# A change to a kernel

A Trainium2 kernel in raw Bass. Each change is traced through the code before it is run; then its result is given, and at the end why.

## The inputs

From the reference program:

~~~python
kernel_name = 'mk_xattn_seq_d2_seqx_r8_39a634'
~~~

The reference program's inputs, by name, type and shape:

~~~text
x: float32 [16, 64, 256]
ctx_2048: float32 [16, 64, 256]
mask_BxS2_bf1: bool [16, 64]
L0_xattn_w_qk: float32 [64, 64]
L0_xattn_w_v: float32 [64, 64]
L0_xattn_b_v: float32 [64]
L0_xattn_w_t: float32 [64, 64]
L0_xattn_b_t: float32 [64]
L1_xattn_ln1_w: float32 [256]
L1_xattn_ln1_b: float32 [256]
L1_xattn_q_w: float32 [256, 256]
L1_xattn_q_b: float32 [256]
L1_xattn_k_w: float32 [256, 256]
L1_xattn_k_b: float32 [256]
L1_xattn_v_w: float32 [256, 256]
L1_xattn_v_b: float32 [256]
L1_xattn_cproj_w: float32 [256, 256]
L1_xattn_cproj_b: float32 [256]
L1_xattn_ln2_w: float32 [256]
L1_xattn_ln2_b: float32 [256]
L1_xattn_fc_w: float32 [256, 1024]
L1_xattn_fc_b: float32 [1024]
L1_xattn_proj_w: float32 [1024, 256]
L1_xattn_proj_b: float32 [256]
~~~

## The kernel

This version passes the check below.

~~~python
from contextlib import ExitStack
import concourse.bass as bass
from concourse import mybir
F32 = mybir.dt.float32
F32R = mybir.dt.float32r
U8 = mybir.dt.uint8
ALU = mybir.AluOpType
ACT = mybir.ActivationFunctionType
AX = mybir.AxisListType
P = 128
BANK = 512
EXP_LN_SET = 6
FLOAT_MIN = -3.4028234663852886e38
LN_EPS = 1e-5
COLSUM_EPS = 1e-7
LN1_W, LN1_B, Q_B, K_B, V_B, LN2_W, LN2_B = range(0, 14, 2)
FC_B = 14
L0_BV, L0_BT = 22, 23
VEC_ROWS = 24
def xattn_two_layers(nc, A, out):
    B, C, D = A["x"].shape
    H = 16
    HD = D // H
    FF = A["L1_xattn_fc_w"].shape[1]
    N = B // 2
    HALVES = 2
    NH = N // HALVES
    TOK = NH * P
    G = D // P
    J = P // (2 * HD)
    HP = G * J
    M = FF // P
    SCALE = float(HD) ** -0.5
    W = 2 * BANK
    WPARTS = 2 * G * FF // W
    with ExitStack() as ctx:
        def sb(name, shape, dt=F32):
            return ctx.enter_context(nc.sbuf_tensor(name, shape, dt))
        def sem(name):
            return ctx.enter_context(nc.semaphore(name))
        wqk = sb("wqk", [P, C])
        wv0 = sb("wv0", [P, C])
        wt0 = sb("wt0", [P, C])
        gram = sb("gram", [P, P])
        wtT = sb("wtT", [P, P])
        wtvT = sb("wtvT", [P, P])
        bv_cols = sb("bv_cols", [P, P])
        wtbv = sb("wtbv", [P, P])
        ident = sb("ident", [P, P])
        ones = sb("ones", [P, P])
        vec0_rows = sb("vec0_rows", [VEC_ROWS - L0_BV, P])
        vec_rows = sb("vec_rows", [L0_BV, P])
        vec = sb("vec", [P, VEC_ROWS])
        parity = sb("parity", [P, 2])
        half_power = sb("half_power", [P, 1])
        wq = sb("wq", [P, G, D])
        wk = sb("wk", [P, G, D])
        wv = sb("wv", [P, G, D])
        wc = sb("wc", [P, G, D])
        wstage = sb("wstage", [P, W])
        wfc = [sb("wfc_hi", [P, G, FF], F32R), sb("wfc_lo", [P, G, FF], F32R)]
        wpj = [sb("wpj_hi", [P, M, D], F32R), sb("wpj_lo", [P, M, D], F32R)]
        cproj_b = sb("cproj_b", [P, D])
        proj_b = sb("proj_b", [P, D])
        mask8 = sb("mask8", [P, N, C], U8)
        maskadd = sb("maskadd", [P, N, C])
        rows = sb("rows", [P, N, D])
        ys = sb("ys", [P, N, D])
        ctxT = sb("ctxT", [P, G, TOK])
        keys = sb("keys", [P, G, 2, N * P])
        vals = sb("vals", [P, N, 2, HP, 2 * HD])
        gx = sb("gx", [P, 2, D])
        uext = sb("uext", [P, 2, 2, 3 * C])
        us = sb("us", [P, 2, 2, 2, P])
        att = sb("att", [P, 2, 2, 2, D])
        nmax = sb("nmax", [P, 2, 2, 2])
        rsum = sb("rsum", [P, 2, 2, 2])
        rinv = sb("rinv", [P, 2, 2, 2])
        csln = sb("csln", [P, D])
        csinv = sb("csinv", [P, D])
        mixn = sb("mixn", [P, D])
        rin = sb("rin", [P, 2, D])
        rout = sb("rout", [P, D])
        stats = sb("stats", [P, 6])
        mv = sb("mv", [P, 2, 2])
        vareps = sb("vareps", [P, 1])
        rstd = sb("rstd", [P, 1])
        xn = sb("xn", [P, 2, D])
        x1T = sb("x1T", [P, G, TOK])
        queries = sb("queries", [P, G, N * P])
        probs = sb("probs", [P, 2, G * BANK])
        smax = sb("smax", [P, H])
        psums = sb("psums", [P, 2, H])
        pinv = sb("pinv", [P, 2, H])
        prT = sb("prT", [P, HP, P])
        hdT = sb("hdT", [P, G, P])
        hn = sb("hn", [P, 2, D])
        hidf = sb("hidf", [P, G, P])
        hidT = [sb("hidT_hi", [P, G, N * P], F32R), sb("hidT_lo", [P, G, N * P], F32R)]
        act_ff = ys[:, 0:4, :].rearrange("p (k a) d -> p k (a d)", k=2)
        ff = [sb("ff_hi", [P, M, TOK], F32R), sb("ff_lo", [P, M, TOK], F32R)]
        psum = ctx.enter_context(nc.psum_tensor("psum", [P, 8, BANK], F32))
        PROJ0, ENERGY, MIX, WTX, TURN, FILL = 0, 1, 3, 5, 6, 7
        MLP_BANKS = [4, 5, 4, 5]
        SETUP_WT, SETUP_GRAM, SETUP_WTV, SETUP_VEC0, SETUP_WTBV, SETUP_VEC = 6, 5, 3, 4, 4, 6
        PROBST, HEADS = 4, 6
        wt_loaded, wqk_loaded, wv0_loaded = sem("wt_loaded"), sem("wqk_loaded"), sem("wv0_loaded")
        vec0_loaded, vec_loaded = sem("vec0_loaded"), sem("vec_loaded")
        x_loaded = [sem(f"x_loaded{i}") for i in range(3)]
        y_loaded = [sem(f"y_loaded{i}") for i in range(3)]
        w_loaded = {k: sem("w_loaded_" + k) for k in ("k", "v", "q", "c", "part", "cb", "pb", "mask")}
        diag_zeroed, ones_ready, ident_ready, zeros_ready = map(sem, ("diag_zeroed", "ones_ready", "ident_ready",
                                                                      "zeros_ready"))
        vec0_turned, vec0_ready, vec_turned, vec_ready, wt_turned, wt_ready = map(sem, (
            "vec0_turned", "vec0_ready", "vec_turned", "vec_ready", "wt_turned", "wt_ready"))
        bv_ready, gram_made, gram_ready, wtv_made, wtv_ready, wtbv_made, wtbv_ready = map(sem, (
            "bv_ready", "gram_made", "gram_ready", "wtv_made", "wtv_ready", "wtbv_made", "wtbv_ready"))
        mask_ready, parity_ready, stored = map(sem, ("mask_ready", "parity_ready", "stored"))
        S = {k: sem(k) for k in (
            "part_hi part_lo ctx_turned ctx_ready keys_made keys_ready values_made values_ready "
            "proj_made proj_ready energy_made energy_max energy_exp rowsum_inv scaled_u mixed wtx_made colsum_ln "
            "colsum_inv mix_normed relu_in relu_out x1_ready x1_stats x1_meanvar x1_vareps x1_rstd x1_normed x1_turned "
            "x1t_ready queries_made queries_ready x1_plus_bias scores_made scores_masked scores_max scores_shifted "
            "probs_exp probs_sum probs_inv probs_ready probs_turned probst_ready heads_made heads_ready attn_made "
            "hidden_ready hid_stats hid_meanvar hid_vareps hid_rstd hid_normed hid_turned hidf_ready hid_hi hid_lo "
            "hid_plus_bias fc_made gelu_ready ff_hi ff_lo mlp_made out_ready").split()}
        def wait(eng, name, count):
            if count > 0:
                eng.wait_ge(S[name], count)
        def bank(n):
            return psum[:, n, :]
        def halfbank(n, k):
            return psum[:, n, k * D:(k + 1) * D]
        def col(i):
            return vec[:, i:i + 1]
        def pairs(t, a, b):
            return t[2 * a:2 * b].rearrange("(n e) c m -> (e c) n m", e=2)
        LOADS = [(0, 1), (1, NH), (NH, N)]
        def landed(eng, sems, n):
            for (a, b), s in zip(LOADS, sems):
                if a <= n < b:
                    eng.wait_ge(s, 16)
        scores_ps = psum[:, 0:J, 0:G * P]
        probsT_ps = psum[:, PROBST:PROBST + 2, :].rearrange("p a (b t) -> p (a b) t", t=P)
        AT = N + 1
        STEPS = range(-1, AT + N + 3)
        UNITS = [(kind, h, i) for h in range(HALVES) for kind in ("ctx", "keys", "values") for i in range(2)]
        FILL_A = {-1: 0, 0: 1, 1: 3, 2: 5, 3: 6, 4: 8, 5: 9, 6: 10, 7: 11}
        FILL_B = {0: 2, 1: 4, 3: 7}
        QUERIES = {7: 0, 11: 1}
        WARM_UP = 6
        SPLIT = {1: 0, 2: 1, 4: 2, 6: 3}
        MLP = {AT + 7: [("fc", 0), ("fc", 1)], AT + 7.3: [("fc", 2), ("fc", 3)], AT + 8: [("fc", 4), ("fc", 5)],
               AT + 8.3: [("fc", 6), ("fc", 7)], AT + 9: [("pj", 0), ("pj", 1)], AT + 9.3: [],
               AT + 10: [("pj", 2), ("pj", 3)], AT + 10.3: []}
        def units(at, t):
            return [UNITS[at[t]]] if t in at else []
        block = ctx.enter_context(nc.Block())
        def load_vec(eng, layer, name, at, done):
            v = A[f"L{layer}_xattn_" + name]
            if layer == 0:
                dst = vec0_rows[at - L0_BV:at - L0_BV + 1, :].rearrange("r (e c) -> r e c", e=2)
                src = v.rearrange("(r o c) -> r o c", r=1, o=1).broadcast_to([1, 2, C])
            else:
                dst, src = vec_rows[at:at + v.shape[0] // P, :], v.rearrange("(r p) -> r p", p=P)
            eng.dma_start(dst, src).then_inc(done, 16)
        def load_twice(eng, name, w, done):
            src = A["L0_xattn_" + name].rearrange("(o c) m -> o c m", o=1).broadcast_to([2, C, C])
            eng.dma_start(w[:], src).then_inc(done, 16)
        def load_weight(eng, name, w, s):
            eng.dma_start(w[:], A["L1_xattn_" + name].rearrange("(g p) n -> p g n", p=P)).then_inc(w_loaded[s], 16)
        def load_pairs(eng, name, dst, sems, i):
            a, b = LOADS[i]
            eng.dma_start(dst[:, a:b, :], pairs(A[name], a, b)).then_inc(sems[i], 16)
        @block.sync
        def _(sp):
            load_twice(sp, "w_t", wt0, wt_loaded)
            load_twice(sp, "w_v", wv0, wv0_loaded)
            load_pairs(sp, "x", rows, x_loaded, 0)
            load_pairs(sp, "x", rows, x_loaded, 1)
            load_weight(sp, "k_w", wk, "k")
            for name, at in (("ln1_w", LN1_W), ("ln1_b", LN1_B), ("q_b", Q_B), ("k_b", K_B), ("v_b", V_B),
                             ("ln2_w", LN2_W), ("ln2_b", LN2_B), ("fc_b", FC_B)):
                load_vec(sp, 1, name, at, vec_loaded)
            load_weight(sp, "v_w", wv, "v")
            load_pairs(sp, "ctx_2048", ys, y_loaded, 2)
            load_pairs(sp, "x", rows, x_loaded, 2)
            load_weight(sp, "q_w", wq, "q")
            load_weight(sp, "cproj_w", wc, "c")
            fc = A["L1_xattn_fc_w"].rearrange("(g p) n -> g p n", p=P)
            pj = A["L1_xattn_proj_w"].rearrange("(a m p) n -> a p m n", p=P, m=W // D)
            for c in range(WPARTS):
                wait(sp, "part_lo", c)
                if c < G:
                    sp.dma_start(wstage[:], fc[c]).then_inc(w_loaded["part"], 16)
                else:
                    sp.dma_start(wstage[:].rearrange("p (m n) -> p m n", n=D), pj[c - G]
                                 ).then_inc(w_loaded["part"], 16)
            for n in range(N):
                wait(sp, "out_ready", n + 1)
                sp.dma_start(pairs(out, n, n + 1), rows[:, n:n + 1, :]).then_inc(stored, 16)
            sp.wait_ge(stored, N * 16)
        @block.gpsimd
        def _(pool):
            pool.memset(ones[:], 1.0).then_inc(ones_ready, 1)
            pool.wait_ge(ones_ready, 1)
            pool.affine_select(out=ident[:], in_=ones[:], compare_op=ALU.is_equal, fill=0.0, base=0,
                               pattern=[[-1, P]], channel_multiplier=1).then_inc(ident_ready, 1)
            load_vec(pool, 0, "b_v", L0_BV, vec0_loaded)
            load_vec(pool, 0, "b_t", L0_BT, vec0_loaded)
            pool.memset(half_power[:], -0.5).then_inc(zeros_ready, 1)
            pool.memset(uext[:], 1.0).then_inc(zeros_ready, 1)
            pool.memset(vals[:], 0.0).then_inc(zeros_ready, 1)
            for e in range(2):
                src = A["mask_BxS2_bf1"].rearrange("(n e) k -> e n k", e=2)[e:e + 1].broadcast_to([C, N, C])
                pool.dma_start(mask8[e * C:(e + 1) * C, :, :], src).then_inc(w_loaded["mask"], 16)
            pool.wait_ge(zeros_ready, 3)
            def inverse_std(name, n, meanvar):
                wait(pool, name + "_meanvar", n + 1)
                pool.tensor_scalar(vareps[:], meanvar[:, n % 2, 1:2], LN_EPS, 1.0, ALU.add,
                                   ALU.mult).then_inc(S[name + "_vareps"], 1)
                wait(pool, name + "_vareps", n + 1)
                pool.tensor_tensor(rstd[:], vareps[:], half_power[:], ALU.pow).then_inc(S[name + "_rstd"], 1)
                wait(pool, name + "_rstd", n + 1)
            for t in STEPS:
                n = t - 2
                if 0 <= n < N:
                    wait(pool, "relu_out", n + 1)
                    pool.tensor_tensor(rows[:, n, :], rows[:, n, :], rout[:], ALU.add).then_inc(S["x1_ready"], 1)
                n = t
                if 0 <= n < N:
                    for e in range(2):
                        wait(pool, "rowsum_inv", 2 * n + e + 1)
                        wait(pool, "mixed", 2 * (n - 2) + e + 1)
                        for j in range(2):
                            pool.tensor_scalar(us[:, n % 2, e, j, :], uext[:, n % 2, j, e * C:e * C + P],
                                               rinv[:, n % 2, e, j:j + 1], 1.0, ALU.mult,
                                               ALU.mult).then_inc(S["scaled_u"], 1)
                if t == 0:
                    for name, w, s in (("cproj_b", cproj_b, "cb"), ("proj_b", proj_b, "pb")):
                        src = A["L1_xattn_" + name].rearrange("(o d) -> o d", o=1).broadcast_to([P, D])
                        pool.dma_start(w[:], src).then_inc(w_loaded[s], 16)
                n = t - 2
                if 0 <= n < N:
                    inverse_std("x1", n, mv)
                    wait(pool, "x1_turned", n - 1)
                    pool.tensor_scalar(xn[:, n % 2, :], rows[:, n, :], mv[:, n % 2, 0:1], rstd[:, 0:1], ALU.subtract,
                                       ALU.mult).then_inc(S["x1_normed"], 1)
                    if n == 0:
                        pool.wait_ge(w_loaded["cb"], 16)
                        pool.wait_ge(w_loaded["pb"], 16)
                    wait(pool, "x1_normed", n + 1)
                    pool.tensor_tensor(rows[:, n, :], rows[:, n, :], cproj_b[:], ALU.add).then_inc(S["x1_plus_bias"], 1)
                if t in SPLIT:
                    c = SPLIT[t]
                    wait(pool, "part_hi", c + 1)
                    hi, lo = (wfc, wpj)[c // G]
                    k = c % G
                    hi, lo = (x[:, k, :] if c < G else x[:, k * (W // D):(k + 1) * (W // D), :] for x in (hi, lo))
                    src = wstage[:] if c < G else wstage[:].rearrange("p (m n) -> p m n", n=D)
                    pool.tensor_tensor(lo, src, hi.bitcast(F32), ALU.subtract).then_inc(S["part_lo"], 1)
                n = t - AT - 2
                if 0 <= n < N:
                    inverse_std("hid", n, mv)
                    wait(pool, "hid_turned", n - 1)
                    pool.tensor_scalar(hn[:, n % 2, :], rows[:, n, :], mv[:, n % 2, 0:1], rstd[:, 0:1], ALU.subtract,
                                       ALU.mult).then_inc(S["hid_normed"], 1)
                    wait(pool, "hid_normed", n + 1)
                    pool.tensor_tensor(rows[:, n, :], rows[:, n, :], proj_b[:], ALU.add).then_inc(S["hid_plus_bias"], 1)
                n = t - AT - 3
                if 0 <= n < N:
                    wait(pool, "hid_hi", n + 1)
                    cols = slice(n * P, (n + 1) * P)
                    pool.tensor_tensor(hidT[1][:, :, cols], hidf[:], hidT[0][:, :, cols].bitcast(F32),
                                       ALU.subtract).then_inc(S["hid_lo"], 1)
                n = t - AT + 1
                if 0 <= n < N:
                    wait(pool, "probs_inv", n + 1)
                    heads = probs[:, n % 2, :].rearrange("p (h k) -> p h k", h=H)
                    pool.tensor_tensor(heads, heads, pinv[:, n % 2, :].unsqueeze(2).broadcast_to([P, H, C]),
                                       ALU.mult).then_inc(S["probs_ready"], 1)
        def gelu(act, h, unit):
            k = M * h + unit[1]
            wait(act, "fc_made", k + 1)
            wait(act, "ff_lo", k - 1)
            act.activation(act_ff[:, k % 2, :], bank(k % 4), ACT.Gelu_apprx_tanh,
                           bias=col(FC_B + unit[1])).then_inc(S["gelu_ready"], 1)
        @block.scalar
        def _(act):
            load_twice(act, "w_qk", wqk, wqk_loaded)
            load_pairs(act, "ctx_2048", ys, y_loaded, 0)
            load_pairs(act, "ctx_2048", ys, y_loaded, 1)
            def identity(dst, src, bias, scale, done):
                act.activation(dst, src, ACT.Identity, bias=bias, scale=scale).then_inc(S[done], 1)
            def fill(unit):
                kind, h, i = unit
                if kind == "ctx":
                    wait(act, "ctx_turned", 2 * h + i + 1)
                    wait(act, "values_made", 2 * h)
                    act.copy(ctxT[:, :, 2 * i * P:2 * (i + 1) * P].rearrange("p g (a t) -> p a g t", a=2),
                             bank(FILL).rearrange("p (a g t) -> p a g t", a=2, g=G)).then_inc(S["ctx_ready"], 1)
                if kind == "values":
                    wait(act, "values_made", 2 * h + i + 1)
                    if h == i == 0:
                        act.wait_ge(zeros_ready, 3)
                    for a in range(2):
                        n = NH * h + 2 * i + a
                        for e in range(2):
                            src = psum[e * C:(e + 1) * C, FILL, a * D:(a + 1) * D].rearrange(
                                "p (i b d) -> p i b d", b=2, d=HD)
                            for b in range(2):
                                act.copy(vals[b * C:(b + 1) * C, n, e, :, b * HD:(b + 1) * HD],
                                         src[:, :, b, :]).then_inc(S["values_ready"], 1)
            def energy_exp(n, e):
                wait(act, "energy_max", 2 * n + e + 1)
                wait(act, "mixed", 2 * (n - 2) + e + 1)
                for j in range(2):
                    act.activation(att[:, n % 2, e, j, :], halfbank(ENERGY + e, j), ACT.Exp,
                                   bias=nmax[:, n % 2, e, j:j + 1],
                                   accum_out=rsum[:, n % 2, e, j:j + 1]).then_inc(S["energy_exp"], 1)
            act.add_instruction(mybir.InstLoadActFuncSet(name=nc.get_next_instruction_name(),
                                                         act_func_set_id=EXP_LN_SET, ins=[], outs=[]))
            for t in STEPS:
                if 0 <= t < N:
                    energy_exp(t, 0)
                n = t - 2
                if 0 <= n < N:
                    wait(act, "relu_in", n + 1)
                    wait(act, "x1_ready", n)
                    if n == 0:
                        act.wait_ge(vec0_ready, 1)
                    act.activation(rout[:], rin[:, n % 2, :], ACT.Relu, bias=col(L0_BT)).then_inc(S["relu_out"], 1)
                if 0 <= t < N:
                    energy_exp(t, 1)
                for u in units(FILL_A, t):
                    fill(u)
                n = t - 1
                if 0 <= n < N:
                    wait(act, "wtx_made", n + 1)
                    for e in range(2):
                        act.activation(csln[e * C:(e + 1) * C, :],
                                       psum[(1 - e) * C:(2 - e) * C, MIX + n % 2, e * D:(e + 1) * D], ACT.Ln,
                                       bias=COLSUM_EPS).then_inc(S["colsum_ln"], 1)
                    wait(act, "colsum_ln", 2 * n + 2)
                    wait(act, "mix_normed", 2 * n)
                    act.activation(csinv[:], csln[:], ACT.Exp, scale=-1.0).then_inc(S["colsum_inv"], 1)
                for u in units(FILL_B, t):
                    fill(u)
                if t in QUERIES:
                    for g in range(G):
                        wait(act, "queries_made", G * QUERIES[t] + g + 1)
                        identity(queries[:, g, QUERIES[t] * TOK:(QUERIES[t] + 1) * TOK], bank(FILL), col(Q_B + g), 1.0,
                                 "queries_ready")
                n = t - 3
                if 0 <= n < N:
                    wait(act, "x1_turned", n + 1)
                    wait(act, "queries_made", G * (n // NH))
                    if n == 0:
                        act.wait_ge(vec_ready, 1)
                    for g in range(G):
                        identity(x1T[:, g, (n % NH) * P:(n % NH + 1) * P], psum[:, TURN, g * P:(g + 1) * P],
                                 col(LN1_B + g), col(LN1_W + g), "x1t_ready")
                n = t - AT - 3
                if 0 <= n < N:
                    wait(act, "hid_turned", n + 1)
                    wait(act, "hid_lo", n)
                    for g in range(G):
                        identity(hidf[:, g, :], psum[:, FILL, g * P:(g + 1) * P], col(LN2_B + g), col(LN2_W + g),
                                 "hidf_ready")
                for u in MLP.get(t, []):
                    gelu(act, 0, u) if u[0] == "fc" else None
                n = t - AT - 1
                if 0 <= n < N:
                    wait(act, "heads_made", n + 1)
                    for g in range(G):
                        identity(hdT[:, g, :], psum[:, HEADS, g * P:(g + 1) * P], col(V_B + g), 1.0, "heads_ready")
                for u in MLP.get(t + 0.3, []):
                    gelu(act, 0, u) if u[0] == "fc" else None
                n = t - AT + 1
                if 0 <= n < N:
                    wait(act, "scores_shifted", n + 1)
                    act.activation(probs[:, n % 2, :], probs[:, n % 2, :], ACT.Exp,
                                   scale=SCALE).then_inc(S["probs_exp"], 1)
                n = t - AT
                if 0 <= n < N:
                    wait(act, "probs_turned", n + 1)
                    act.copy(prT[:, 0:HP // 2, :].rearrange("p a t -> p (a t)"), bank(PROBST)
                             ).then_inc(S["probst_ready"], 1)
            for m in range(M):
                gelu(act, 1, ("fc", m))
        @block.vector
        def _(dve):
            for w in (wtT, gram, wtvT):
                ins = dve.memset(w[:], 0.0)
            ins.then_inc(diag_zeroed, 1)
            dve.wait_ge(ident_ready, 1)
            dve.tensor_reduce(parity[:], ident[:].rearrange("p (j a d) -> p a j d", a=2, d=HD), AX.XY,
                              ALU.add).then_inc(parity_ready, 1)
            dve.wait_ge(diag_zeroed, 1)
            def diagonal(dst, b, done):
                for e in range(2):
                    r = slice(e * C, (e + 1) * C)
                    dve.tensor_copy(dst[r, r], psum[r, b, 0:C]).then_inc(done, 1)
            dve.wait_ge(wt_turned, 1)
            diagonal(wtT, SETUP_WT, wt_ready)
            dve.wait_ge(gram_made, 1)
            diagonal(gram, SETUP_GRAM, gram_ready)
            dve.wait_ge(vec0_turned, 1)
            dve.tensor_copy(vec[:, L0_BV:VEC_ROWS], psum[:, SETUP_VEC0, 0:VEC_ROWS - L0_BV]).then_inc(vec0_ready, 1)
            dve.wait_ge(wtv_made, 1)
            diagonal(wtvT, SETUP_WTV, wtv_ready)
            dve.wait_ge(vec0_ready, 1)
            dve.tensor_scalar(bv_cols[:], ones[:], col(L0_BV), None, ALU.mult).then_inc(bv_ready, 1)
            def fill(unit):
                kind, h, g = unit
                if kind == "keys":
                    if h == g == 0:
                        dve.wait_ge(parity_ready, 1)
                        dve.wait_ge(vec_turned, 1)
                        dve.tensor_copy(vec[:, 0:L0_BV], psum[:, SETUP_VEC, 0:L0_BV]).then_inc(vec_ready, 1)
                        dve.wait_ge(vec_ready, 1)
                    wait(dve, "keys_made", 2 * h + g + 1)
                    for a in range(2):
                        dve.tensor_scalar(keys[:, g, a, h * TOK:(h + 1) * TOK], bank(FILL), col(K_B + g),
                                          parity[:, a:a + 1], ALU.add, ALU.mult).then_inc(S["keys_ready"], 1)
            def mean_var(name, n):
                dve.bn_stats(stats[:], rows[:, n, :]).then_inc(S[name + "_stats"], 1)
                wait(dve, name + "_stats", n + 1)
                dve.bn_aggr(mv[:, n % 2, :], stats[:]).then_inc(S[name + "_meanvar"], 1)
            def split_ff(h, m):
                k = M * h + m
                wait(dve, "gelu_ready", k + 1)
                wait(dve, "mlp_made", NH * h)
                dve.tensor_copy(ff[0][:, m, :], act_ff[:, k % 2, :]).then_inc(S["ff_hi"], 1)
                wait(dve, "ff_hi", k + 1)
                dve.tensor_tensor(ff[1][:, m, :], act_ff[:, k % 2, :], ff[0][:, m, :].bitcast(F32),
                                  ALU.subtract).then_inc(S["ff_lo"], 1)
            def result(h, i):
                n = NH * h + i
                wait(dve, "mlp_made", n + 1)
                wait(dve, "hid_plus_bias", n + 1)
                dve.tensor_tensor(rows[:, n, :], halfbank(MLP_BANKS[i], 0), rows[:, n, :],
                                  ALU.add).then_inc(S["out_ready"], 1)
            def mlp_unit(h, unit):
                (split_ff if unit[0] == "fc" else result)(h, unit[1])
            for t in STEPS:
                n = t
                if 0 <= n < N:
                    for e in range(2):
                        wait(dve, "energy_made", 2 * n + e + 1)
                        wait(dve, "energy_exp", 2 * (2 * (n - 2) + e + 1))
                        dve.tensor_reduce(nmax[:, n % 2, e, :], bank(ENERGY + e).rearrange("p (j m) -> p j m", j=2),
                                          AX.X, ALU.max, negate=True).then_inc(S["energy_max"], 1)
                n = t + 1
                if 0 <= n < N:
                    wait(dve, "proj_made", n + 1)
                    dve.tensor_copy(gx[:, n % 2, :], halfbank(PROJ0, 0)).then_inc(S["proj_ready"], 1)
                    wait(dve, "scaled_u", 4 * (n - 1))
                    if n == 0:
                        dve.wait_ge(wtbv_made, 1)
                        dve.tensor_copy(wtbv[:], psum[:, SETUP_WTBV, 0:P]).then_inc(wtbv_ready, 1)
                        dve.wait_ge(wtbv_ready, 1)
                        dve.wait_ge(zeros_ready, 3)
                    dst = uext[:, n % 2, :, :].rearrange("p j (b c) -> p j b c", b=3)[:, :, 0:3:2, :]
                    dve.tensor_tensor(dst, halfbank(PROJ0, 1).rearrange("p (j b c) -> p j b c", j=2, b=2),
                                      wtbv[:].rearrange("p (b c) -> p b c", b=2).unsqueeze(1)
                                      .broadcast_to([P, 2, 2, C]), ALU.add).then_inc(S["proj_ready"], 1)
                n = t
                if 0 <= n < N:
                    for e in range(2):
                        wait(dve, "energy_exp", 2 * (2 * n + e + 1))
                        wait(dve, "scaled_u", 4 * (n - 1))
                        dve.reciprocal(rinv[:, n % 2, e, :], rsum[:, n % 2, e, :]).then_inc(S["rowsum_inv"], 1)
                for u in units(FILL_A, t):
                    fill(u)
                n = t - 2
                if 0 <= n < N:
                    wait(dve, "x1_ready", n + 1)
                    mean_var("x1", n)
                if t in SPLIT:
                    c = SPLIT[t]
                    dve.wait_ge(w_loaded["part"], 16 * (c + 1))
                    k = c % G
                    hi = wfc[0][:, k, :] if c < G else wpj[0][:, k * (W // D):(k + 1) * (W // D), :]
                    src = wstage[:] if c < G else wstage[:].rearrange("p (m n) -> p m n", n=D)
                    dve.tensor_copy(hi, src).then_inc(S["part_hi"], 1)
                for u in units(FILL_B, t):
                    fill(u)
                if t == 5:
                    dve.wait_ge(w_loaded["mask"], 32)
                    dve.tensor_scalar(maskadd[:], mask8[:], -1.0, -FLOAT_MIN, ALU.add,
                                      ALU.mult).then_inc(mask_ready, 1)
                n = t - 1
                if 0 <= n < N:
                    wait(dve, "colsum_inv", n + 1)
                    for e in range(2):
                        dve.tensor_tensor(mixn[e * C:(e + 1) * C, :],
                                          psum[e * C:(e + 1) * C, MIX + n % 2, e * D:(e + 1) * D],
                                          csinv[e * C:(e + 1) * C, :], ALU.mult).then_inc(S["mix_normed"], 1)
                    wait(dve, "mix_normed", 2 * n + 2)
                    wait(dve, "relu_out", n - 1)
                    dve.tensor_tensor(rin[:, n % 2, :], halfbank(WTX, 0), mixn[:],
                                      ALU.subtract).then_inc(S["relu_in"], 1)
                n = t - AT - 2
                if 0 <= n < N:
                    wait(dve, "attn_made", n + 1)
                    wait(dve, "x1_plus_bias", n + 1)
                    dve.tensor_tensor(rows[:, n, :], halfbank(HEADS, 0), rows[:, n, :],
                                      ALU.add).then_inc(S["hidden_ready"], 1)
                    wait(dve, "hidden_ready", n + 1)
                    mean_var("hid", n)
                n = t - AT - 3
                if 0 <= n < N:
                    wait(dve, "hidf_ready", 2 * n + 2)
                    dve.tensor_copy(hidT[0][:, :, n * P:(n + 1) * P], hidf[:]).then_inc(S["hid_hi"], 1)
                for u in MLP.get(t, []):
                    mlp_unit(0, u)
                n = t - AT + 1
                s = n % 2
                if 0 <= n < N:
                    def heads():
                        return probs[:, s, :].rearrange("p (h k) -> p h k", h=H)
                    wait(dve, "scores_made", n + 1)
                    if n == 0:
                        dve.wait_ge(mask_ready, 1)
                    wait(dve, "probs_turned", n - 1)
                    dve.tensor_tensor(probs[:, s, :].rearrange("p (j i k) -> p j i k", j=J, k=C),
                                      scores_ps.rearrange("p j (i k) -> p j i k", k=C),
                                      maskadd[:, n:n + 1, :].unsqueeze(1).broadcast_to([P, J, H // J, C]),
                                      ALU.add).then_inc(S["scores_masked"], 1)
                    wait(dve, "scores_masked", n + 1)
                    dve.tensor_reduce(smax[:], heads(), AX.X, ALU.max).then_inc(S["scores_max"], 1)
                    wait(dve, "scores_max", n + 1)
                    dve.tensor_tensor(heads(), heads(), smax[:].unsqueeze(2).broadcast_to([P, H, C]),
                                      ALU.subtract).then_inc(S["scores_shifted"], 1)
                    wait(dve, "probs_exp", n + 1)
                    dve.tensor_reduce(psums[:, s, :], heads(), AX.X, ALU.add).then_inc(S["probs_sum"], 1)
                    wait(dve, "probs_sum", n + 1)
                    wait(dve, "probs_ready", n - 1)
                    dve.reciprocal(pinv[:, s, :], psums[:, s, :]).then_inc(S["probs_inv"], 1)
                for u in MLP.get(t + 0.3, []):
                    mlp_unit(0, u)
                n = t - AT
                if 0 <= n < N:
                    wait(dve, "probs_turned", n + 1)
                    dve.tensor_copy(prT[:, HP // 2:HP, :].rearrange("p a t -> p (a t)"), bank(PROBST + 1)
                                    ).then_inc(S["probst_ready"], 1)
            for m in range(M):
                mlp_unit(1, ("fc", m))
            for i in range(NH):
                mlp_unit(1, ("pj", i))
        @block.tensor
        def _(pe):
            def mm(dst, lhsT, rhs, start=True, stop=True):
                return pe.matmul(dst, lhsT, rhs, start=start, stop=stop)
            pe.wait_ge(ones_ready, 1)
            for _ in range(WARM_UP):
                mm(psum[:, ENERGY, 0:P], ones[:], ones[:])
            pe.wait_ge(ident_ready, 1)
            pe.wait_ge(wt_loaded, 16)
            for r in (slice(0, C), slice(C, P)):
                ins = mm(psum[r, SETUP_WT, 0:C], wt0[r, :], ident[r, r])
            ins.then_inc(wt_turned, 1)
            pe.wait_ge(wqk_loaded, 16)
            for r in (slice(0, C), slice(C, P)):
                ins = mm(psum[r, SETUP_GRAM, 0:C], wqk[r, :], wqk[r, :])
            ins.then_inc(gram_made, 1)
            pe.wait_ge(vec0_loaded, 2 * 16)
            pe.transpose(psum[:, SETUP_VEC0, 0:VEC_ROWS - L0_BV], vec0_rows[:],
                         ident[0:VEC_ROWS - L0_BV, 0:VEC_ROWS - L0_BV]).then_inc(vec0_turned, 1)
            pe.wait_ge(wv0_loaded, 16)
            pe.wait_ge(wt_ready, 2)
            for r in (slice(0, C), slice(C, P)):
                ins = mm(psum[r, SETUP_WTV, 0:C], wv0[r, :], wtT[r, r])
            ins.then_inc(wtv_made, 1)
            def free_fill(i):
                if i > 0:
                    kind, h, k = UNITS[i - 1]
                    wait(pe, *{"ctx": ("ctx_ready", 2 * h + k + 1), "keys": ("keys_ready", 2 * (2 * h + k + 1)),
                               "values": ("values_ready", 8 * (2 * h + k + 1))}[kind])
            def fill(i):
                kind, h, k = UNITS[i]
                free_fill(i)
                if kind == "ctx":
                    for a in range(2):
                        n = NH * h + 2 * k + a
                        landed(pe, y_loaded, n)
                        for g in range(G):
                            ins = pe.transpose(psum[:, FILL, a * D + g * P:a * D + (g + 1) * P],
                                               ys[:, n, g * P:(g + 1) * P], ident[:])
                    ins.then_inc(S["ctx_turned"], 1)
                if kind == "keys":
                    pe.wait_ge(w_loaded["k"], 16)
                    wait(pe, "ctx_ready", 2 * (h + 1))
                    for c in range(G):
                        ins = mm(bank(FILL), wk[:, c, k * P:(k + 1) * P], ctxT[:, c, :], c == 0, c == G - 1)
                    ins.then_inc(S["keys_made"], 1)
                if kind == "values":
                    pe.wait_ge(w_loaded["v"], 16)
                    for a in range(2):
                        tok = slice((2 * k + a) * P, (2 * k + a + 1) * P)
                        for c in range(G):
                            ins = mm(halfbank(FILL, a), ctxT[:, c, tok], wv[:, c, :], c == 0, c == G - 1)
                    ins.then_inc(S["values_made"], 1)
            def mlp_unit(h, unit):
                kind, i = unit
                if kind == "fc":
                    k = M * h + i
                    if k < 4:
                        wait(pe, "scores_masked", N)
                    wait(pe, "gelu_ready", k - 3)
                    wait(pe, "hid_lo", NH * (h + 1))
                    if k == 0:
                        wait(pe, "part_lo", WPARTS)
                    for c in range(G):
                        for a, b in ((0, 0), (0, 1), (1, 0)):
                            ins = mm(bank(k % 4), wfc[a][:, c, i * P:(i + 1) * P],
                                     hidT[b][:, c, h * TOK:(h + 1) * TOK], c == 0 and a + b == 0,
                                     c == G - 1 and (a, b) == (1, 0))
                    ins.then_inc(S["fc_made"], 1)
                else:
                    b0 = MLP_BANKS[i]
                    wait(pe, "probst_ready", 2 * N)
                    wait(pe, "out_ready", NH * h + i - 1)
                    for m in range(M):
                        if i == 0:
                            wait(pe, "ff_lo", M * h + m + 1)
                        for a, b in ((0, 0), (0, 1), (1, 0)):
                            ins = mm(halfbank(b0, 0), ff[a][:, m, i * P:(i + 1) * P], wpj[b][:, m, :],
                                     m == 0 and a + b == 0, m == M - 1 and (a, b) == (1, 0))
                    ins.then_inc(S["mlp_made"], 1)
            for t in STEPS:
                n = t
                if 0 <= n < N:
                    for e in range(2):
                        wait(pe, "proj_ready", 2 * n + 1)
                        wait(pe, "energy_exp", 2 * (2 * (n - 1) + e + 1))
                        landed(pe, y_loaded, n)
                        r = slice(e * C, (e + 1) * C)
                        for j in range(2):
                            ins = mm(halfbank(ENERGY + e, j), ys[r, n, j * P:(j + 1) * P], gx[r, n % 2, :])
                        ins.then_inc(S["energy_made"], 1)
                n = t + 1
                if 0 <= n < N:
                    if n == 0:
                        pe.wait_ge(gram_ready, 2)
                    landed(pe, x_loaded, n)
                    wait(pe, "proj_ready", 2 * n)
                    mm(halfbank(PROJ0, 0), gram[:], rows[:, n, :])
                    if n == 0:
                        pe.wait_ge(wtv_ready, 2)
                    for j in range(2):
                        ins = mm(psum[:, PROJ0, D + j * P:D + (j + 1) * P], rows[:, n, j * P:(j + 1) * P], wtvT[:])
                    ins.then_inc(S["proj_made"], 1)
                    if n == 0:
                        pe.wait_ge(bv_ready, 1)
                        mm(psum[:, SETUP_WTBV, 0:P], bv_cols[:], wtT[:]).then_inc(wtbv_made, 1)
                if t == 0:
                    pe.wait_ge(vec_loaded, 8 * 16)
                    pe.transpose(psum[:, SETUP_VEC, 0:L0_BV], vec_rows[:],
                                 ident[0:L0_BV, 0:L0_BV]).then_inc(vec_turned, 1)
                if t in FILL_A:
                    fill(FILL_A[t])
                n = t - 1
                if 0 <= n < N:
                    for e in range(2):
                        wait(pe, "scaled_u", 2 * (2 * n + e + 1))
                        wait(pe, "mix_normed", 2 * (n - 1))
                        for j in range(2):
                            ins = mm(halfbank(MIX + n % 2, e), us[:, n % 2, e, j, :], att[:, n % 2, e, j, :], j == 0,
                                     j == 1)
                        ins.then_inc(S["mixed"], 1)
                    wait(pe, "relu_in", n)
                    mm(halfbank(WTX, 0), wtT[:], rows[:, n, :]).then_inc(S["wtx_made"], 1)
                if t in FILL_B:
                    fill(FILL_B[t])
                n = t - 3
                if 0 <= n < N:
                    wait(pe, "x1_normed", n + 1)
                    wait(pe, "x1t_ready", 2 * n)
                    for g in range(G):
                        ins = pe.transpose(psum[:, TURN, g * P:(g + 1) * P], xn[:, n % 2, g * P:(g + 1) * P], ident[:])
                    ins.then_inc(S["x1_turned"], 1)
                if t in QUERIES:
                    h = QUERIES[t]
                    if h == 0:
                        pe.wait_ge(w_loaded["q"], 16)
                    wait(pe, "values_ready", 8 * 4)
                    wait(pe, "x1t_ready", 2 * NH * (h + 1))
                    for g in range(G):
                        wait(pe, "queries_ready", G * h + g)
                        for c in range(G):
                            ins = mm(bank(FILL), wq[:, c, g * P:(g + 1) * P], x1T[:, c, :], c == 0, c == G - 1)
                        ins.then_inc(S["queries_made"], 1)
                n = t - AT - 3
                if 0 <= n < N:
                    wait(pe, "hid_normed", n + 1)
                    wait(pe, "queries_ready", 2 * G)
                    wait(pe, "hidf_ready", 2 * n)
                    for g in range(G):
                        ins = pe.transpose(psum[:, FILL, g * P:(g + 1) * P], hn[:, n % 2, g * P:(g + 1) * P], ident[:])
                    ins.then_inc(S["hid_turned"], 1)
                n = t - AT + 1
                if 0 <= n < N:
                    if n == 0:
                        wait(pe, "energy_exp", 4 * N)
                        wait(pe, "mix_normed", 2 * (N - 1))
                    wait(pe, "queries_ready", G * (n // NH + 1))
                    wait(pe, "keys_ready", 4 * (n // NH + 1))
                    wait(pe, "scores_masked", n)
                    for g in range(G):
                        for e in range(2):
                            k = slice(n * P + e * C, n * P + (e + 1) * C)
                            for j in range(J):
                                r = slice(32 * j, 32 * (j + 1))
                                ins = mm(scores_ps[e * C:(e + 1) * C, j, g * P:(g + 1) * P], queries[r, g, k],
                                         keys[r, g, :, k])
                    ins.then_inc(S["scores_made"], 1)
                for u in MLP.get(t, []):
                    mlp_unit(0, u)
                n = t - AT - 1
                if 0 <= n < N:
                    wait(pe, "probst_ready", 2 * (n + 1))
                    wait(pe, "values_ready", 8 * 4)
                    wait(pe, "x1t_ready", 2 * N)
                    wait(pe, "hidden_ready", n)
                    for e in range(2):
                        for g in range(G):
                            for j in range(J):
                                ins = mm(psum[32 * j:32 * (j + 1), HEADS, g * P + e * C:g * P + (e + 1) * C],
                                         vals[:, n, e, g * J + j, :], prT[:, j * G + g, e * C:(e + 1) * C])
                    ins.then_inc(S["heads_made"], 1)
                for u in MLP.get(t + 0.3, []):
                    mlp_unit(0, u)
                n = t - AT
                if 0 <= n < N:
                    if n == 0:
                        wait(pe, "relu_in", N)
                    wait(pe, "probs_ready", n + 1)
                    wait(pe, "probst_ready", 2 * n)
                    for i in range(HP):
                        ins = pe.transpose(probsT_ps[:, i, :], probs[:, n % 2, i * P:(i + 1) * P], ident[:])
                    ins.then_inc(S["probs_turned"], 1)
                n = t - AT - 1
                if 0 <= n < N:
                    if n == 0:
                        pe.wait_ge(w_loaded["c"], 16)
                    wait(pe, "heads_ready", 2 * (n + 1))
                    for c in range(G):
                        ins = mm(halfbank(HEADS, 0), hdT[:, c, :], wc[:, c, :], c == 0, c == G - 1)
                    ins.then_inc(S["attn_made"], 1)
            for m in range(M):
                mlp_unit(1, ("fc", m))
            for i in range(NH):
                mlp_unit(1, ("pj", i))
_OUT = ((16, 64, 256), "float32")
def kernel(**inputs):
    import numpy as _np
    import concourse.bacc as _bacc
    from concourse import mybir as _mybir
    from concourse.bass_utils import run_bass_kernel_spmd as _run
    nc = _bacc.Bacc("TRN2", target_bir_lowering=False, num_devices=1)
    arrays, aps = {}, {}
    for name, a in inputs.items():
        a = _np.ascontiguousarray(a)
        if a.dtype == _np.bool_:
            a = a.view(_np.uint8)
        arrays[f"in_{name}_dram"] = a
        aps[name] = nc.dram_tensor(f"in_{name}_dram", a.shape, _mybir.dt.from_np(a.dtype), kind="ExternalInput").ap()
    out = nc.dram_tensor("out_0_dram", _OUT[0], _mybir.dt.from_np(_np.dtype(_OUT[1])), kind="ExternalOutput").ap()
    xattn_two_layers(nc, aps, out)
    r = _run(nc, [arrays], core_ids=[0])
    return r.results[0]["out_0_dram"]
~~~

## The check

Each version is built for the chip and then run in the instruction-level simulator with its race detector on. The run must end, and the outputs must be finite and agree with the reference within bounds. A version can fail by a data race, a semaphore race, a deadlock, NaN or inf, wrong values, a read of memory that it has not written, or a refusal by the build. The simulator fills memory that was never written with NaN and refuses most reads of bytes that still belong to an earlier tile.

## Change 1, to the kernel above

~~~diff
--- before.py
+++ after.py
@@ -52,6 +52,7 @@
         vec_rows = sb("vec_rows", [L0_BV, P])
         vec = sb("vec", [P, VEC_ROWS])
         parity = sb("parity", [P, 2])
+        keys_b = sb("keys_b", [P, G, 2])
         half_power = sb("half_power", [P, 1])
         wq = sb("wq", [P, G, D])
         wk = sb("wk", [P, G, D])
@@ -115,7 +116,8 @@
             "vec0_turned", "vec0_ready", "vec_turned", "vec_ready", "wt_turned", "wt_ready"))
         bv_ready, gram_made, gram_ready, wtv_made, wtv_ready, wtbv_made, wtbv_ready = map(sem, (
             "bv_ready", "gram_made", "gram_ready", "wtv_made", "wtv_ready", "wtbv_made", "wtbv_ready"))
-        mask_ready, parity_ready, stored = map(sem, ("mask_ready", "parity_ready", "stored"))
+        mask_ready, parity_ready, keys_b_ready, stored = map(sem, ("mask_ready", "parity_ready", "keys_b_ready",
+                                                                   "stored"))
         S = {k: sem(k) for k in (
             "part_hi part_lo ctx_turned ctx_ready keys_made keys_ready values_made values_ready "
             "proj_made proj_ready energy_made energy_max energy_exp rowsum_inv scaled_u mixed wtx_made colsum_ln "
@@ -145,9 +147,10 @@
         AT = N + 1
         STEPS = range(-1, AT + N + 3)
         UNITS = [(kind, h, i) for h in range(HALVES) for kind in ("ctx", "keys", "values") for i in range(2)]
-        FILL_A = {-1: 0, 0: 1, 1: 3, 2: 5, 3: 6, 4: 8, 5: 9, 6: 10, 7: 11}
-        FILL_B = {0: 2, 1: 4, 3: 7}
+        FILL_A = {-1: 0, 0: 1, 1: 3, 2: 5, 4: 6, 6: 7, 8: 8, 9: 9, 10: 10, 11: 11}
+        FILL_B = {0: 2, 1: 4}
         QUERIES = {7: 0, 11: 1}
+        UNITS_BEFORE = [sum(x <= t for x in list(FILL_A) + list(FILL_B)) for t in QUERIES]
         WARM_UP = 6
         SPLIT = {1: 0, 2: 1, 4: 2, 6: 3}
         MLP = {AT + 7: [("fc", 0), ("fc", 1)], AT + 7.3: [("fc", 2), ("fc", 3)], AT + 8: [("fc", 4), ("fc", 5)],
@@ -299,6 +302,13 @@
                     wait(act, "values_made", 2 * h)
                     act.copy(ctxT[:, :, 2 * i * P:2 * (i + 1) * P].rearrange("p g (a t) -> p a g t", a=2),
                              bank(FILL).rearrange("p (a g t) -> p a g t", a=2, g=G)).then_inc(S["ctx_ready"], 1)
+                if kind == "keys":
+                    wait(act, "keys_made", 2 * h + i + 1)
+                    if h == i == 0:
+                        act.wait_ge(keys_b_ready, G)
+                    for a in range(2):
+                        identity(keys[:, i, a, h * TOK:(h + 1) * TOK], bank(FILL), keys_b[:, i, a:a + 1],
+                                 parity[:, a:a + 1], "keys_ready")
                 if kind == "values":
                     wait(act, "values_made", 2 * h + i + 1)
                     if h == i == 0:
@@ -376,16 +386,16 @@
                         identity(hdT[:, g, :], psum[:, HEADS, g * P:(g + 1) * P], col(V_B + g), 1.0, "heads_ready")
                 for u in MLP.get(t + 0.3, []):
                     gelu(act, 0, u) if u[0] == "fc" else None
+                n = t - AT
+                if 0 <= n < N:
+                    wait(act, "probs_turned", n + 1)
+                    act.copy(prT[:, 0:HP // 2, :].rearrange("p a t -> p (a t)"), bank(PROBST)
+                             ).then_inc(S["probst_ready"], 1)
                 n = t - AT + 1
                 if 0 <= n < N:
                     wait(act, "scores_shifted", n + 1)
                     act.activation(probs[:, n % 2, :], probs[:, n % 2, :], ACT.Exp,
                                    scale=SCALE).then_inc(S["probs_exp"], 1)
-                n = t - AT
-                if 0 <= n < N:
-                    wait(act, "probs_turned", n + 1)
-                    act.copy(prT[:, 0:HP // 2, :].rearrange("p a t -> p (a t)"), bank(PROBST)
-                             ).then_inc(S["probst_ready"], 1)
             for m in range(M):
                 gelu(act, 1, ("fc", m))
         @block.vector
@@ -411,18 +421,6 @@
             diagonal(wtvT, SETUP_WTV, wtv_ready)
             dve.wait_ge(vec0_ready, 1)
             dve.tensor_scalar(bv_cols[:], ones[:], col(L0_BV), None, ALU.mult).then_inc(bv_ready, 1)
-            def fill(unit):
-                kind, h, g = unit
-                if kind == "keys":
-                    if h == g == 0:
-                        dve.wait_ge(parity_ready, 1)
-                        dve.wait_ge(vec_turned, 1)
-                        dve.tensor_copy(vec[:, 0:L0_BV], psum[:, SETUP_VEC, 0:L0_BV]).then_inc(vec_ready, 1)
-                        dve.wait_ge(vec_ready, 1)
-                    wait(dve, "keys_made", 2 * h + g + 1)
-                    for a in range(2):
-                        dve.tensor_scalar(keys[:, g, a, h * TOK:(h + 1) * TOK], bank(FILL), col(K_B + g),
-                                          parity[:, a:a + 1], ALU.add, ALU.mult).then_inc(S["keys_ready"], 1)
             def mean_var(name, n):
                 dve.bn_stats(stats[:], rows[:, n, :]).then_inc(S[name + "_stats"], 1)
                 wait(dve, name + "_stats", n + 1)
@@ -471,8 +469,14 @@
                         wait(dve, "energy_exp", 2 * (2 * n + e + 1))
                         wait(dve, "scaled_u", 4 * (n - 1))
                         dve.reciprocal(rinv[:, n % 2, e, :], rsum[:, n % 2, e, :]).then_inc(S["rowsum_inv"], 1)
-                for u in units(FILL_A, t):
-                    fill(u)
+                if t == 0:
+                    dve.wait_ge(vec_turned, 1)
+                    dve.tensor_copy(vec[:, 0:L0_BV], psum[:, SETUP_VEC, 0:L0_BV]).then_inc(vec_ready, 1)
+                    dve.wait_ge(parity_ready, 1)
+                    dve.wait_ge(vec_ready, 1)
+                    for g in range(G):
+                        dve.tensor_scalar(keys_b[:, g, :], parity[:], col(K_B + g), None,
+                                          ALU.mult).then_inc(keys_b_ready, 1)
                 n = t - 2
                 if 0 <= n < N:
                     wait(dve, "x1_ready", n + 1)
@@ -484,8 +488,6 @@
                     hi = wfc[0][:, k, :] if c < G else wpj[0][:, k * (W // D):(k + 1) * (W // D), :]
                     src = wstage[:] if c < G else wstage[:].rearrange("p (m n) -> p m n", n=D)
                     dve.tensor_copy(hi, src).then_inc(S["part_hi"], 1)
-                for u in units(FILL_B, t):
-                    fill(u)
                 if t == 5:
                     dve.wait_ge(w_loaded["mask"], 32)
                     dve.tensor_scalar(maskadd[:], mask8[:], -1.0, -FLOAT_MIN, ALU.add,
@@ -515,6 +517,11 @@
                     dve.tensor_copy(hidT[0][:, :, n * P:(n + 1) * P], hidf[:]).then_inc(S["hid_hi"], 1)
                 for u in MLP.get(t, []):
                     mlp_unit(0, u)
+                def second_half_of_turned_probs(n):
+                    if 0 <= n < N:
+                        wait(dve, "probs_turned", n + 1)
+                        dve.tensor_copy(prT[:, HP // 2:HP, :].rearrange("p a t -> p (a t)"), bank(PROBST + 1)
+                                        ).then_inc(S["probst_ready"], 1)
                 n = t - AT + 1
                 s = n % 2
                 if 0 <= n < N:
@@ -533,18 +540,16 @@
                     wait(dve, "scores_max", n + 1)
                     dve.tensor_tensor(heads(), heads(), smax[:].unsqueeze(2).broadcast_to([P, H, C]),
                                       ALU.subtract).then_inc(S["scores_shifted"], 1)
+                    second_half_of_turned_probs(n - 1)
                     wait(dve, "probs_exp", n + 1)
                     dve.tensor_reduce(psums[:, s, :], heads(), AX.X, ALU.add).then_inc(S["probs_sum"], 1)
                     wait(dve, "probs_sum", n + 1)
                     wait(dve, "probs_ready", n - 1)
                     dve.reciprocal(pinv[:, s, :], psums[:, s, :]).then_inc(S["probs_inv"], 1)
+                if n == N:
+                    second_half_of_turned_probs(n - 1)
                 for u in MLP.get(t + 0.3, []):
                     mlp_unit(0, u)
-                n = t - AT
-                if 0 <= n < N:
-                    wait(dve, "probs_turned", n + 1)
-                    dve.tensor_copy(prT[:, HP // 2:HP, :].rearrange("p a t -> p (a t)"), bank(PROBST + 1)
-                                    ).then_inc(S["probst_ready"], 1)
             for m in range(M):
                 mlp_unit(1, ("fc", m))
             for i in range(NH):
@@ -581,6 +586,8 @@
             def fill(i):
                 kind, h, k = UNITS[i]
                 free_fill(i)
+                if i == UNITS_BEFORE[0]:
+                    wait(pe, "queries_ready", G)
                 if kind == "ctx":
                     for a in range(2):
                         n = NH * h + 2 * k + a
@@ -685,7 +692,7 @@
                     h = QUERIES[t]
                     if h == 0:
                         pe.wait_ge(w_loaded["q"], 16)
-                    wait(pe, "values_ready", 8 * 4)
+                    free_fill(UNITS_BEFORE[h])
                     wait(pe, "x1t_ready", 2 * NH * (h + 1))
                     for g in range(G):
                         wait(pe, "queries_ready", G * h + g)
@@ -721,7 +728,7 @@
                 n = t - AT - 1
                 if 0 <= n < N:
                     wait(pe, "probst_ready", 2 * (n + 1))
-                    wait(pe, "values_ready", 8 * 4)
+                    wait(pe, "values_ready", 8 * (n // 2 + 1))
                     wait(pe, "x1t_ready", 2 * N)
                     wait(pe, "hidden_ready", n)
                     for e in range(2):
~~~

### Trace

1. Hunks in order.
 - `keys_b` [P,2,2] F32 in SBUF, and the semaphore `keys_b_ready`.
 - `FILL_A`/`FILL_B` rescheduled; `UNITS_BEFORE` added (bank FILL=7).
 - ACT `fill` gains "keys"; DVE `fill` and both its calls go.
 - ACT copies turned probs (bank 4) before the next Exp.
 - DVE gains a t==0 block: vec copy from bank 6, then `keys_b`.
 - DVE's bank 5 copy moves inside the scores block, plus an `n == N` tail.
 - PE: `queries_ready` wait in `fill`; `free_fill` replaces a `values_ready` wait; the heads' `values_ready` count is relaxed.

2. Constants: N=8, NH=4, TOK=512, G=2, J=4, HP=8, AT=9, steps -1..19. `SPLIT` runs to part 3 and MLP to fc 7, so WPARTS=4, FF=1024, M=8.

3. Does `keys_b` fit? Bytes per partition before the change:
 - Setup: 768 (wqk, wv0, wt0) + 3584 (seven 512 B squares) + 1024 (vec rows) + 108 (vec, parity, half_power) = 5484.
 - Weights: 8192 + 4096 + 16384 + 16384, biases 2048, masks 2560: 55148.
 - rows/ys 16384, ctxT 4096, keys 16384, vals 16384: 108396.
 - gx 2048, uext 3072, us 4096, att 8192, three smalls 96, csln/csinv/mixn 3072, rin/rout 3072, stats to rstd 48: 132092.
 - xn 2048, x1T 4096, queries 8192, probs 8192, softmax smalls 320, prT 4096, hdT/hn/hidf 4096, hidT 16384, ff 32768: 212284.

 The new total is 212300. The Trainium skill (SBUF) gives about 208 KiB usable, 212992. Rounding every small tensor up to 64 B reaches 212800, still inside. The margin is thin but positive. Semaphores come to about 103 of the 256 on the core, of which some are reserved.

4. Are the keys the same numbers? The old form was (k + b)·parity. The new `identity(..., keys_b[:, i, a:a + 1], parity[:, a:a + 1], ...)` gives parity·k + b·parity, since ScalarE computes func(scale·in + bias). Pointer scale and bias are already used for x1T. The `keys_b` instruction writes [P,2] from parity and `col(K_B + g)`, the same form as `bv_cols`. Equal.

5. Who orders `keys_b`, `parity` and `vec`? DVE waits `parity_ready`, then `vec_ready`, then issues two increments of `keys_b_ready`; ACT waits for G=2 before its first keys unit. Its later units follow on the same queue. parity is covered transitively. ACT's x1T columns keep their own `vec_ready` wait at n==0.

6. Is bank 6 freed before `TURN` at t=3? PE waits `x1_normed` 1, which needs pool, which needs `x1_meanvar` from DVE at t=2. DVE itself waited on `vec_ready` at t=0, so the vec copy has finished by then. Before the bank 6 vec transpose at t=0, PE had already waited `wt_ready` 2.

7. Unit order on bank 7. Units run 0 (t=-1), 1 and 2 (t=0), 3 and 4 (t=1), 5 (t=2), 6 (t=4), 7 (t=6), queries 0 (t=7), 8 (t=8), 9, 10, 11 (t=11), queries 1 (t=11). `UNITS_BEFORE` counts 6+2=8 and 10+2=12.
 - Unit 3: `keys_ready` 2 from ACT at t=0. Unit 4: `keys_ready` 4.
 - Unit 6: `values_ready` 16, and each values unit adds 8.
 - Queries 0: `free_fill(8)` waits unit 7, `ctx_ready` 4.
 - Unit 8: `queries_ready` 2, so both query reads of bank 7 are over.
 - Units 9, 10, 11: `keys_ready` 6, 8, then `values_ready` 24.
 - Queries 1: `values_ready` 32. Hidden transposes from t=12 wait `queries_ready` 4.

 Every handover has its wait.

8. Can ctxT be overwritten too early? Unit 6's ACT copy waits `values_made` 2. Matmuls complete in program order, so the h=0 keys and values have read it. Keys h=1 wait `ctx_ready` 4.

9. Deadlock at t=0? DVE reaches its block after rinv, needing `energy_exp` 4, which ACT issues before its FILL_B keys wait. PE sends `vec_turned` before either fill of that step. At t=1 PE's fill 3 precedes mix, and ACT serves keys 3 before `wtx_made`; PE's unit 4 then needs `keys_ready` 4, already issued. No cycle.

10. Scores: n=0..3 need `keys_ready` 4, and n=4 at t=12 needs 8, given at t=9. `queries_ready` 4 comes at t=11. Does losing DVE's key waits expose bank 0? Scores wait `mix_normed` 14, a DVE increment of t=7, later in its FIFO queue than `proj_ready` 16 at t=6. Covered.

11. Heads with `8 * (n // 2 + 1)`. Values unit (h,i) writes n=4h+2i and the next, index n//2. For n=0: 8; n=4: 24; n=7: 32, reached at t=11, while that head runs at t=17. Units 10 and 11 write vals rows 4..7 while heads 0 and 1 read rows 0 and 1; disjoint. The zero fill stays ordered through ACT's `zeros_ready`.

12. Reordered probs, t=9. DVE masks and shifts n=1 (`scores_shifted` 2), then waits `probs_turned` 1. PE gives that after scores 1, on `probs_ready` 1 (pool, from DVE's t=8 reciprocal) and `relu_in` 8 (DVE t=8). ACT waits `probs_turned` 1, copies, then runs Exp for n=1, and DVE then passes `probs_exp` 2. PE's transposes of n=0 do not need the inverse of n=1. No cycle.

13. Could prT change under a reader? Copy n+1 waits `probs_turned` n+2, whose transposes follow heads n on PE. Transposes wait `probst_ready` 2n; ACT reads bank 4 and DVE bank 5. The probs slot is reused only after `probs_turned` n-1.

14. The tail, t=16. DVE does split_ff 0 and 1, then `second_half_of_turned_probs(7)`, then 2 and 3. PE's transposes of n=7 follow fc 2 and 3, whose `gelu_ready` counts are at most 0, so DVE is not awaited through the split. Heads 6 need `probst_ready` 14: DVE's share came in the n=7 block of t=15, ACT's at t=15. ACT's gelu 2 and 3 need `ff_lo` 1 and 2, issued before DVE's new wait. Heads 7 at t=17 have 16. The inner `n` is a parameter, so the loop's n is untouched, and n-1=-1 is skipped.

15. Weighing: no fault was found. The riskiest new access is queries sharing bank 7 between units 7 and 8, closed by `free_fill(UNITS_BEFORE[h])` and `wait(pe, "queries_ready", G)`. The residual doubt is the thin SBUF margin. The forecast is a pass.

Verdict before the run: it passes the check (chance of passing: 91 in 100).

### Result

The version passed the check.

## Why change 1 passed

A near version deadlocked:

~~~text
DeadlockException: Deadlock detected!
simulate(): machine quiescent with 14 timeline(s) still parked — deadlock:
  Core 0: ACT waits for PE, PE waits for ACT.
  Core 0: ACT is stuck at I-542 (Activation, kernel.py:296): queries_made (Sem170) is 0 and must be >= 1. PE I-1530 (Matmult, kernel.py:559) would add 1, but comes 2 instructions after I-1528, where PE is stuck; 3 more instructions would add to it.
  Core 0: PE is stuck at I-1528 (EventSemaphore, just before kernel.py:559): values_ready (Sem147) is 16 and must be >= 32. ACT I-582 (TensorCopy, kernel.py:321) wo
~~~

From that version to this one:

~~~diff
--- before.py
+++ after.py
@@ -151,4 +151,5 @@
         FILL_B = {0: 2, 1: 4}
         QUERIES = {7: 0, 11: 1}
+        UNITS_BEFORE = [sum(x <= t for x in list(FILL_A) + list(FILL_B)) for t in QUERIES]
         WARM_UP = 6
         SPLIT = {1: 0, 2: 1, 4: 2, 6: 3}
@@ -586,4 +587,6 @@
                 kind, h, k = UNITS[i]
                 free_fill(i)
+                if i == UNITS_BEFORE[0]:
+                    wait(pe, "queries_ready", G)
                 if kind == "ctx":
                     for a in range(2):
@@ -690,5 +693,5 @@
                     if h == 0:
                         pe.wait_ge(w_loaded["q"], 16)
-                    wait(pe, "values_ready", 8 * 4)
+                    free_fill(UNITS_BEFORE[h])
                     wait(pe, "x1t_ready", 2 * NH * (h + 1))
                     for g in range(G):
@@ -726,5 +729,5 @@
                 if 0 <= n < N:
                     wait(pe, "probst_ready", 2 * (n + 1))
-                    wait(pe, "values_ready", 8 * 4)
+                    wait(pe, "values_ready", 8 * (n // 2 + 1))
                     wait(pe, "x1t_ready", 2 * N)
                     wait(pe, "hidden_ready", n)
~~~

The easiest place to break is the query step at t=7, where `QUERIES` shares bank 7 with units now spread to t=11. By then only eight units have run (six from `FILL_A`, two from `FILL_B`), so `values_ready` stands at 16.

The near version kept `wait(pe, "values_ready", 8 * 4)` there. Its message shows PE at I-1528 wanting 32 with 16 present, and ACT at I-542 wanting `queries_made` 1. The remaining 16 increments come from values units 10 and 11, which ACT copies only at t=10 and t=11, behind I-542 in its in-order stream. The message is cut off at I-582, which is likely one of those copies.

`free_fill(UNITS_BEFORE[h])` asks only for the last unit issued: `ctx_ready` 4 at t=7, `values_ready` 32 at t=11. With the bank handed over in a new order, unit 8 needs `wait(pe, "queries_ready", G)`, since its own `free_fill` is already met. Without it, overwriting bank 7 before ACT's read is likely (not run).

The head wait had the same cycle: head 0 at t=10 would want 32 with at most 24 obtainable before PE reaches unit 11 (not run). `8 * (n // 2 + 1)` asks 8.

The rule, from code and message: a wait must not need an increment whose producer sits behind the waiter.

On a chip. No chip run of this version is shown, and a pass in the simulator leaves that open.

The trace in hindsight. The forecast was right. Step 7 decided it: units before the query steps count 8 and 12, `free_fill(8)` needs `ctx_ready` 4, unit 8 needs `queries_ready` 2, and queries 1 need `values_ready` 32. Step 11 closed the head wait with 8, 24 and 32, though it did not note that a fixed 32 would have stopped head 0 at t=10.

The byte total 212300 and the 103 semaphores also hold.

Step 9 tested cycles only at t=0 and t=1; the cycle of the near version lay at t=7, covered by step 7's counts. Step 3's rounding to 64 bytes was a guess about the allocator. The pass settles that doubt about space; the reordered probs copies of steps 12 to 14 it settles for the simulator only.

To carry over. When units that share a PSUM bank are rescheduled around another user of that bank, recompute every fixed semaphore count at that step from the units actually issued before it, and check that both handovers, into and out of the other user, still have a wait.
